# Feed-forward 3x3 convolution: contiguous padded-row reads of the split image, wider PSUM rows, and the matching GELU read and first split

A Trainium2 kernel in raw Bass, reviewed for correctness before it was run.

## The reference

~~~python
import numpy as np
import jax
import jax.numpy as jnp
def _softmax(x, axis=-1):
    return jax.nn.softmax(x, axis=axis)
def _gelu(x):
    return jax.nn.gelu(x, approximate=True)
def _silu(x):
    return jax.nn.silu(x)
def _sigmoid(x):
    return jax.nn.sigmoid(x)
def _layernorm(x, axis=-1, eps=1e-05):
    m = jnp.mean(x, axis=axis, keepdims=True)
    v = jnp.var(x, axis=axis, keepdims=True)
    return (x - m) / jnp.sqrt(v + eps)
def _scatter_add(tgt, idx, src, axis=0):
    return tgt.at[idx].add(src)
def _segment_sum(src, seg, n):
    return jax.ops.segment_sum(src, seg, n)
kernel_name = 'mk_conv_seq_d2_conv_nhwc192_r4_908793'
def setup_inputs(seed: int=0):
    np.random.seed(seed)
    _w = jnp.asarray
    def _rec_inputs():
        import jax
        import jax.numpy as jnp
        _gk = jax.random.key(seed)
        x = -0.000357 + 1 * jax.random.normal(jax.random.fold_in(_gk, 1), (32, 56, 56, 48), jnp.float32)
        return x
    x = _rec_inputs()
    def _L0_conv_setup():
        import jax, jax.numpy as jnp
        import numpy as np
        from jax import lax
        def quick_gelu(x):
            return x * jax.nn.sigmoid(1.702 * x)
        key = jax.random.key(seed)
        ks = jax.random.split(key, 12)
        B, H, W, C, D, M = (32, 56, 56, 48, 16, 8)
        g = lambda k, shape, s: jax.random.normal(k, shape, jnp.float32) * s
        return {'x': jax.random.normal(ks[0], (B, H, W, C), jnp.float32), 'W1': g(ks[1], (16, C), 0.05), 'b1': jnp.zeros((16,), jnp.float32), 'W2': g(ks[2], (16, 16), 0.05), 'b2': jnp.zeros((16,), jnp.float32), 'mask_token': g(ks[3], (M, 16), 0.05), 'Wh': g(ks[4], (D * D * 9, 16), 0.02), 'bh': g(ks[5], (D * D * 9,), 0.02), 'Wd': g(ks[6], (D, C), 0.05), 'bd': jnp.zeros((D,), jnp.float32), 'Wu': g(ks[7], (C, D), 0.02), 'bu': jnp.zeros((C,), jnp.float32)}
    _L0_conv_all = _L0_conv_setup()
    _L0_conv_in = {k: v for k, v in _L0_conv_all.items() if k in ('W1', 'b1', 'W2', 'b2', 'mask_token', 'Wh', 'bh', 'Wd', 'bd', 'Wu', 'bu')}
    del _L0_conv_all
    def _L1_conv_setup():
        import jax, jax.numpy as jnp
        import numpy as np
        B, H, W, C = (32, 56, 56, 48)
        WS, SHIFT, HEADS = (7, 3, 6)
        HEAD_DIM = C // HEADS
        SCALE = 0.17677669529663687
        HIDDEN = 4 * C
        N = WS * WS
        EPS = 0.001
        def _rel_index(ws):
            coords = np.stack(np.meshgrid(np.arange(ws), np.arange(ws), indexing='ij')).reshape(2, -1)
            rel = (coords[:, :, None] - coords[:, None, :]).transpose(1, 2, 0)
            rel[:, :, 0] += ws - 1
            rel[:, :, 1] += ws - 1
            rel[:, :, 0] *= 2 * ws - 1
            return rel.sum(-1)
        def _attn_mask(h, w, ws, ss):
            img = np.zeros((h, w), np.float32)
            cnt = 0
            for hs in (slice(0, -ws), slice(-ws, -ss), slice(-ss, None)):
                for wsl in (slice(0, -ws), slice(-ws, -ss), slice(-ss, None)):
                    img[hs, wsl] = cnt
                    cnt += 1
            win = img.reshape(h // ws, ws, w // ws, ws).transpose(0, 2, 1, 3).reshape(-1, ws * ws)
            diff = win[:, None, :] - win[:, :, None]
            return np.where(diff != 0, -100.0, 0.0).astype(np.float32)
        REL_IDX = jnp.asarray(_rel_index(WS).reshape(-1))
        ATTN_MASK = jnp.asarray(_attn_mask(H, W, WS, SHIFT))
        NW = ATTN_MASK.shape[0]
        def _window_partition(x, ws):
            b, h, w, c = x.shape
            x = x.reshape(b, h // ws, ws, w // ws, ws, c).transpose(0, 1, 3, 2, 4, 5)
            return x.reshape(-1, ws, ws, c)
        def _window_reverse(x, ws, h, w):
            c = x.shape[-1]
            x = x.reshape(-1, h // ws, w // ws, ws, ws, c).transpose(0, 1, 3, 2, 4, 5)
            return x.reshape(-1, h, w, c)
        def _layer_norm(x, g, b):
            mu = jnp.mean(x, axis=-1, keepdims=True)
            var = jnp.var(x, axis=-1, keepdims=True)
            return (x - mu) * jax.lax.rsqrt(var + EPS) * g + b
        def _forward(x, ln1_g, ln1_b, w_qkv, b_qkv, bias_table, w_proj, b_proj, ln2_g, ln2_b, w_ffn1, bn1_scale, bn1_shift, w_ffn2, bn2_scale, bn2_shift):
            shortcut = x
            h = _layer_norm(x, ln1_g, ln1_b)
            h = jnp.roll(h, (-SHIFT, -SHIFT), axis=(1, 2))
            xw = _window_partition(h, WS).reshape(-1, N, C)
            qkv = xw @ w_qkv + b_qkv
            qkv = qkv.reshape(-1, N, 3, HEADS, HEAD_DIM).transpose(2, 0, 3, 1, 4)
            q, k, v = (qkv[0] * SCALE, qkv[1], qkv[2])
            attn = jnp.einsum('whnd,whmd->whnm', q, k)
            rel_bias = bias_table[REL_IDX].reshape(N, N, HEADS).transpose(2, 0, 1)
            attn = attn + rel_bias[None]
            attn = attn.reshape(-1, NW, HEADS, N, N) + ATTN_MASK[None, :, None]
            attn = jax.nn.softmax(attn.reshape(-1, HEADS, N, N), axis=-1)
            o = jnp.einsum('whnm,whmd->whnd', attn, v)
            o = o.transpose(0, 2, 1, 3).reshape(-1, N, C)
            o = o @ w_proj + b_proj
            o = _window_reverse(o.reshape(-1, WS, WS, C), WS, H, W)
            o = jnp.roll(o, (SHIFT, SHIFT), axis=(1, 2))
            x = shortcut + o
            y = _layer_norm(x, ln2_g, ln2_b)
            dn = ('NHWC', 'HWIO', 'NHWC')
            y = jax.lax.conv_general_dilated(y, w_ffn1, (1, 1), 'SAME', dimension_numbers=dn)
            y = y * bn1_scale + bn1_shift
            y = jax.nn.gelu(y, approximate=False)
            y = jax.lax.conv_general_dilated(y, w_ffn2, (1, 1), 'SAME', dimension_numbers=dn)
            y = y * bn2_scale + bn2_shift
            return x + y
        key = jax.random.key(seed)
        ks = jax.random.split(key, 8)
        s = lambda n: 0.02
        return {'x': jax.random.normal(ks[0], (B, H, W, C), jnp.float32), 'ln1_g': jnp.ones((C,), jnp.float32), 'ln1_b': jnp.zeros((C,), jnp.float32), 'w_qkv': jax.random.normal(ks[1], (C, 3 * C), jnp.float32) * C ** (-0.5), 'b_qkv': jnp.zeros((3 * C,), jnp.float32), 'bias_table': jax.random.truncated_normal(ks[2], -2.0, 2.0, ((2 * WS - 1) ** 2, HEADS), jnp.float32) * 0.02, 'w_proj': jax.random.normal(ks[3], (C, C), jnp.float32) * C ** (-0.5), 'b_proj': jnp.zeros((C,), jnp.float32), 'ln2_g': jnp.ones((C,), jnp.float32), 'ln2_b': jnp.zeros((C,), jnp.float32), 'w_ffn1': jax.random.normal(ks[4], (3, 3, C, HIDDEN), jnp.float32) * (9 * C) ** (-0.5), 'bn1_scale': jnp.ones((HIDDEN,), jnp.float32), 'bn1_shift': jnp.zeros((HIDDEN,), jnp.float32), 'w_ffn2': jax.random.normal(ks[5], (1, 1, HIDDEN, C), jnp.float32) * HIDDEN ** (-0.5), 'bn2_scale': jnp.ones((C,), jnp.float32), 'bn2_shift': jnp.zeros((C,), jnp.float32)}
    _L1_conv_all = _L1_conv_setup()
    _L1_conv_in = {k: v for k, v in _L1_conv_all.items() if k in ('ln1_g', 'ln1_b', 'w_qkv', 'b_qkv', 'bias_table', 'w_proj', 'b_proj', 'ln2_g', 'ln2_b', 'w_ffn1', 'bn1_scale', 'bn1_shift', 'w_ffn2', 'bn2_scale', 'bn2_shift')}
    del _L1_conv_all
    return {'x': x, 'L0_conv_W1': _L0_conv_in['W1'], 'L0_conv_b1': _L0_conv_in['b1'], 'L0_conv_W2': _L0_conv_in['W2'], 'L0_conv_b2': _L0_conv_in['b2'], 'L0_conv_mask_token': _L0_conv_in['mask_token'], 'L0_conv_Wh': _L0_conv_in['Wh'], 'L0_conv_bh': _L0_conv_in['bh'], 'L0_conv_Wd': _L0_conv_in['Wd'], 'L0_conv_bd': _L0_conv_in['bd'], 'L0_conv_Wu': _L0_conv_in['Wu'], 'L0_conv_bu': _L0_conv_in['bu'], 'L1_conv_ln1_g': _L1_conv_in['ln1_g'], 'L1_conv_ln1_b': _L1_conv_in['ln1_b'], 'L1_conv_w_qkv': _L1_conv_in['w_qkv'], 'L1_conv_b_qkv': _L1_conv_in['b_qkv'], 'L1_conv_bias_table': _L1_conv_in['bias_table'], 'L1_conv_w_proj': _L1_conv_in['w_proj'], 'L1_conv_b_proj': _L1_conv_in['b_proj'], 'L1_conv_ln2_g': _L1_conv_in['ln2_g'], 'L1_conv_ln2_b': _L1_conv_in['ln2_b'], 'L1_conv_w_ffn1': _L1_conv_in['w_ffn1'], 'L1_conv_bn1_scale': _L1_conv_in['bn1_scale'], 'L1_conv_bn1_shift': _L1_conv_in['bn1_shift'], 'L1_conv_w_ffn2': _L1_conv_in['w_ffn2'], 'L1_conv_bn2_scale': _L1_conv_in['bn2_scale'], 'L1_conv_bn2_shift': _L1_conv_in['bn2_shift']}
def reference(x, L0_conv_W1, L0_conv_b1, L0_conv_W2, L0_conv_b2, L0_conv_mask_token, L0_conv_Wh, L0_conv_bh, L0_conv_Wd, L0_conv_bd, L0_conv_Wu, L0_conv_bu, L1_conv_ln1_g, L1_conv_ln1_b, L1_conv_w_qkv, L1_conv_b_qkv, L1_conv_bias_table, L1_conv_w_proj, L1_conv_b_proj, L1_conv_ln2_g, L1_conv_ln2_b, L1_conv_w_ffn1, L1_conv_bn1_scale, L1_conv_bn1_shift, L1_conv_w_ffn2, L1_conv_bn2_scale, L1_conv_bn2_shift):
    import jax
    import jax.numpy as jnp
    def _L0_conv_ref(x, W1, b1, W2, b2, mask_token, Wh, bh, Wd, bd, Wu, bu):
        import jax, jax.numpy as jnp
        import numpy as np
        from jax import lax
        def quick_gelu(x):
            return x * jax.nn.sigmoid(1.702 * x)
        B, H, W_, C = x.shape
        D = Wd.shape[0]
        M = mask_token.shape[0]
        pf = jax.nn.relu(jnp.einsum('bhwc,kc->bhwk', x, W1) + b1)
        pf = jnp.einsum('bhwk,jk->bhwj', pf, W2) + b2
        mask = jnp.einsum('bhwk,mk->mbhw', pf, mask_token)
        mask = jax.nn.softmax(mask.reshape(M, B, -1), axis=-1).reshape(M, B, H, W_)
        mwf = (mask.sum(0)[..., None] * pf).sum(axis=(1, 2))
        conv_w = (jnp.einsum('bk,ok->bo', mwf, Wh) + bh).reshape(B, D, D, 3, 3)
        xd = jnp.einsum('bhwc,dc->bhwd', x, Wd) + bd
        xp = quick_gelu(xd.transpose(0, 3, 1, 2))
        def conv1(xi, wi):
            return lax.conv_general_dilated(xi[None], wi, (1, 1), [(1, 1), (1, 1)])[0]
        xc = jax.vmap(conv1)(xp, conv_w)
        xd2 = quick_gelu(xc.transpose(0, 2, 3, 1))
        xu = jnp.einsum('bhwd,cd->bhwc', xd2, Wu) + bu
        return xu + x
    def _L1_conv_ref(x, ln1_g, ln1_b, w_qkv, b_qkv, bias_table, w_proj, b_proj, ln2_g, ln2_b, w_ffn1, bn1_scale, bn1_shift, w_ffn2, bn2_scale, bn2_shift):
        import jax, jax.numpy as jnp
        import numpy as np
        B, H, W, C = (32, 56, 56, 48)
        WS, SHIFT, HEADS = (7, 3, 6)
        HEAD_DIM = C // HEADS
        SCALE = 0.17677669529663687
        HIDDEN = 4 * C
        N = WS * WS
        EPS = 0.001
        def _rel_index(ws):
            coords = np.stack(np.meshgrid(np.arange(ws), np.arange(ws), indexing='ij')).reshape(2, -1)
            rel = (coords[:, :, None] - coords[:, None, :]).transpose(1, 2, 0)
            rel[:, :, 0] += ws - 1
            rel[:, :, 1] += ws - 1
            rel[:, :, 0] *= 2 * ws - 1
            return rel.sum(-1)
        def _attn_mask(h, w, ws, ss):
            img = np.zeros((h, w), np.float32)
            cnt = 0
            for hs in (slice(0, -ws), slice(-ws, -ss), slice(-ss, None)):
                for wsl in (slice(0, -ws), slice(-ws, -ss), slice(-ss, None)):
                    img[hs, wsl] = cnt
                    cnt += 1
            win = img.reshape(h // ws, ws, w // ws, ws).transpose(0, 2, 1, 3).reshape(-1, ws * ws)
            diff = win[:, None, :] - win[:, :, None]
            return np.where(diff != 0, -100.0, 0.0).astype(np.float32)
        REL_IDX = jnp.asarray(_rel_index(WS).reshape(-1))
        ATTN_MASK = jnp.asarray(_attn_mask(H, W, WS, SHIFT))
        NW = ATTN_MASK.shape[0]
        def _window_partition(x, ws):
            b, h, w, c = x.shape
            x = x.reshape(b, h // ws, ws, w // ws, ws, c).transpose(0, 1, 3, 2, 4, 5)
            return x.reshape(-1, ws, ws, c)
        def _window_reverse(x, ws, h, w):
            c = x.shape[-1]
            x = x.reshape(-1, h // ws, w // ws, ws, ws, c).transpose(0, 1, 3, 2, 4, 5)
            return x.reshape(-1, h, w, c)
        def _layer_norm(x, g, b):
            mu = jnp.mean(x, axis=-1, keepdims=True)
            var = jnp.var(x, axis=-1, keepdims=True)
            return (x - mu) * jax.lax.rsqrt(var + EPS) * g + b
        def _forward(x, ln1_g, ln1_b, w_qkv, b_qkv, bias_table, w_proj, b_proj, ln2_g, ln2_b, w_ffn1, bn1_scale, bn1_shift, w_ffn2, bn2_scale, bn2_shift):
            shortcut = x
            h = _layer_norm(x, ln1_g, ln1_b)
            h = jnp.roll(h, (-SHIFT, -SHIFT), axis=(1, 2))
            xw = _window_partition(h, WS).reshape(-1, N, C)
            qkv = xw @ w_qkv + b_qkv
            qkv = qkv.reshape(-1, N, 3, HEADS, HEAD_DIM).transpose(2, 0, 3, 1, 4)
            q, k, v = (qkv[0] * SCALE, qkv[1], qkv[2])
            attn = jnp.einsum('whnd,whmd->whnm', q, k)
            rel_bias = bias_table[REL_IDX].reshape(N, N, HEADS).transpose(2, 0, 1)
            attn = attn + rel_bias[None]
            attn = attn.reshape(-1, NW, HEADS, N, N) + ATTN_MASK[None, :, None]
            attn = jax.nn.softmax(attn.reshape(-1, HEADS, N, N), axis=-1)
            o = jnp.einsum('whnm,whmd->whnd', attn, v)
            o = o.transpose(0, 2, 1, 3).reshape(-1, N, C)
            o = o @ w_proj + b_proj
            o = _window_reverse(o.reshape(-1, WS, WS, C), WS, H, W)
            o = jnp.roll(o, (SHIFT, SHIFT), axis=(1, 2))
            x = shortcut + o
            y = _layer_norm(x, ln2_g, ln2_b)
            dn = ('NHWC', 'HWIO', 'NHWC')
            y = jax.lax.conv_general_dilated(y, w_ffn1, (1, 1), 'SAME', dimension_numbers=dn)
            y = y * bn1_scale + bn1_shift
            y = jax.nn.gelu(y, approximate=False)
            y = jax.lax.conv_general_dilated(y, w_ffn2, (1, 1), 'SAME', dimension_numbers=dn)
            y = y * bn2_scale + bn2_shift
            return x + y
        return _forward(x, ln1_g, ln1_b, w_qkv, b_qkv, bias_table, w_proj, b_proj, ln2_g, ln2_b, w_ffn1, bn1_scale, bn1_shift, w_ffn2, bn2_scale, bn2_shift)
    def _gn(v, G=32, eps=1e-05):
        B_, H_, W_, C_ = v.shape
        g = v.reshape(B_, H_, W_, G, C_ // G)
        m = jnp.mean(g, axis=(1, 2, 4), keepdims=True)
        s = jnp.var(g, axis=(1, 2, 4), keepdims=True)
        return ((g - m) / jnp.sqrt(s + eps)).reshape(v.shape)
    def _ln_c(v, eps=1e-06):
        m = jnp.mean(v, axis=-1, keepdims=True)
        s = jnp.var(v, axis=-1, keepdims=True)
        return (v - m) / jnp.sqrt(s + eps)
    def _ln_t(v, eps=1e-05):
        m = jnp.mean(v, axis=-1, keepdims=True)
        s = jnp.var(v, axis=-1, keepdims=True)
        return (v - m) / jnp.sqrt(s + eps)
    def _to_tokens(v):
        B_, H_, W_, C_ = v.shape
        return v.reshape(B_, H_ * W_, C_)
    def _from_tokens(t, like):
        return t.reshape(like.shape)
    x = _L0_conv_ref(x, L0_conv_W1, L0_conv_b1, L0_conv_W2, L0_conv_b2, L0_conv_mask_token, L0_conv_Wh, L0_conv_bh, L0_conv_Wd, L0_conv_bd, L0_conv_Wu, L0_conv_bu)
    x = _L1_conv_ref(x, L1_conv_ln1_g, L1_conv_ln1_b, L1_conv_w_qkv, L1_conv_b_qkv, L1_conv_bias_table, L1_conv_w_proj, L1_conv_b_proj, L1_conv_ln2_g, L1_conv_ln2_b, L1_conv_w_ffn1, L1_conv_bn1_scale, L1_conv_bn1_shift, L1_conv_w_ffn2, L1_conv_bn2_scale, L1_conv_bn2_shift)
    return x
_drawn_inputs = setup_inputs
def setup_inputs(seed=0):
    import zlib
    import numpy as np
    out = dict(_drawn_inputs(seed))
    spreads = {'L0_conv_b1': (0.0, 0.8),
     'L0_conv_b2': (0.0, 0.8),
     'L0_conv_bd': (0.0, 0.8),
     'L0_conv_bu': (0.0, 2.0),
     'L1_conv_ln1_g': (1.0, 0.6),
     'L1_conv_ln1_b': (0.0, 0.8),
     'L1_conv_b_qkv': (0.0, 0.8),
     'L1_conv_b_proj': (0.0, 2.0),
     'L1_conv_ln2_g': (1.0, 0.6),
     'L1_conv_ln2_b': (0.0, 0.8),
     'L1_conv_bn1_scale': (1.0, 0.6),
     'L1_conv_bn1_shift': (0.0, 2.0),
     'L1_conv_bn2_scale': (1.0, 0.6),
     'L1_conv_bn2_shift': (0.0, 2.0)}
    factors = {'L0_conv_W1': 8.0,
     'L0_conv_W2': 8.0,
     'L0_conv_mask_token': 8.0,
     'L0_conv_Wh': 7.467,
     'L0_conv_bh': 32.769,
     'L0_conv_Wd': 8.0,
     'L0_conv_Wu': 7.821,
     'L1_conv_bias_table': 64.0,
     'L1_conv_w_qkv': 8.0,
     'L1_conv_w_proj': 8.0,
     'L1_conv_w_ffn1': 8.0,
     'L1_conv_w_ffn2': 8.0}
    for name, (base, spread) in spreads.items():
        noise = np.random.default_rng([zlib.crc32(name.encode()), seed]).standard_normal(out[name].shape)
        drawn = base * np.exp(spread * noise) if base else spread * noise
        out[name] = jnp.asarray(drawn.astype(out[name].dtype))
    for name, factor in factors.items():
        out[name] = (out[name] * factor).astype(out[name].dtype)
    return out
~~~

## The kernel before

This version passed the check below.

Parts that the change does not touch are left out, as marked.

~~~python
from contextlib import ExitStack
import numpy as np
import concourse.bass as bass
from concourse import mybir
F32 = mybir.dt.float32
F32R = mybir.dt.float32r
ALU = mybir.AluOpType
ACT = mybir.ActivationFunctionType
AX = mybir.AxisListType
B, H, W, C = 32, 56, 56, 48
D, M = 16, 8
WS, SHIFT, HEADS = 7, 3, 6
HD = C // HEADS
HID = 4 * C
N = WS * WS
NWC = W // WS
HW = H * W
SCALE = 0.17677669529663687
EPS = 1e-3
TAPS = 9
GI = 128 // D
PAIRS = GI // 2
GROUPS = B // GI
P1 = 2 * C
R1 = 8
T1 = R1 * W
C1 = H // R1
FIRST = 2
STORES = 5
BO = 64
PP = BO + C
T2 = WS * W
RC = H // WS
CHUNKS = RC * B // 2
OP = BO + C + HEADS
HN = HEADS * N
DUOS = NWC // 2
YW = W + 2
TY = WS * YW
XP = W + SHIFT
class Pack:
    def __init__(self, shapes):
        self.place, self.width = {}, 0
        for name, (rows, cols) in shapes.items():
            self.place[name] = (rows, self.width, cols)
            self.width += cols
    def at(self, tile, name):
        rows, start, cols = self.place[name]
        return tile[0:rows, start:start + cols]
    def filled(self, arrays):
        out = np.zeros((128, self.width), np.float32)
        for name, (rows, start, cols) in self.place.items():
            out[0:rows, start:start + cols] = arrays[name].reshape(rows, cols)
        return out
PACK1 = Pack({
    "w1d": (P1, 4 * D), "w2": (128, 128), "mt": (128, GI * M),
    "wh": (128, 2 * TAPS * D), "bh": (D, TAPS * D), "wu": (128, PAIRS * P1),
    "b1": (128, 1), "b2": (128, 1), "bd": (128, 1), "bu": (P1, 1),
    "same_image": (GI * M, 128), "same_k": (128, 128), "image": (128, GI), "ci": (128, 2 * D),
    "spread_ci": (D, 128),
})
PACK2 = Pack({
    "wq": (PP, PP), "wk": (PP, PP), "wv": (PP, 2 * C), "wvd": (PP, PP), "wp": (PP, PP),
    "g1": (PP, 1), "be1": (PP, 1), "bq": (PP, 1), "bk": (PP, 1), "bv": (PP, 1), "bp": (PP, 1),
    "g2": (PP, 1), "be2": (PP, 1), "rel": (2 * N, HN), "masked": (2 * N, 4 * N),
    "center": (PP, PP), "sum": (PP, PP), "head": (PP, HEADS), "eps": (PP, 1),
    "couple": (2 * N, 2), "vones": (2 * N, HEADS // 2 * HEADS), "den": (OP, PP),
    "ident": (2 * N, 2 * N),
})
PACK3 = Pack({
    "wa": (128, 3 * HID), "wb": (PP, HID), "wf2": (HID // 2, 2 * C),
    "s1": (HID // 2, 2), "t1": (HID // 2, 2), "s2": (C, 1), "t2": (C, 1),
})
def layer0(nc, x, pack, x1s):
    ctx = ExitStack()
    with ctx:
        def sb(name, shape, dtype=F32):
            return ctx.enter_context(nc.sbuf_tensor(name, shape, dtype))
        def sem(name):
            return ctx.enter_context(nc.semaphore(name))
        cw = sb("cw1", [128, PACK1.width])
        xt = [sb(f"xt{k}", [P1, PAIRS, HW]) for k in range(2)]
        hidden = sb("hidden", [128, 2, T1])
        feat = sb("feat", [128, HW])
        mask = sb("mask", [GI * M, HW])
        mid = sb("mid", [128, 2, T1])
        down_hi = sb("down_hi", [128, H + 2, W + 2], F32R)
        down_lo = sb("down_lo", [128, H + 2, W + 2], F32R)
        conv_hi, conv_lo = sb("conv_hi", [128, 2, T1], F32R), sb("conv_lo", [128, 2, T1], F32R)
        cw_hi, cw_lo = sb("cw_hi", [128, TAPS, D], F32R), sb("cw_lo", [128, TAPS, D], F32R)
        cwt_hi = sb("cwt_hi", [128, TAPS, GI, D], F32R)
# ... lines 92 to 103 left out
        ps = [ctx.enter_context(nc.psum_tensor(f"pa{i}", [128, 512], F32)) for i in range(8)]
# ... lines 105 to 119 left out
        def w(name):
            return PACK1.at(cw, name)
        wh = w("wh").rearrange("c (s n) -> c s n", s=2)
        ci = w("ci").rearrange("c (s n) -> c s n", s=2)
        def cols(c):
            return slice(c * T1, (c + 1) * T1)
        block = ctx.enter_context(nc.Block())
        @block.sync
        def _(sp):
            sp.dma_start(cw[:, :], pack).then_inc(weights_in, 16)
            def load(k, g):
                for part, signal in ((slice(0, FIRST * T1), x_in[k]), (slice(FIRST * T1, HW), x_rest_in[k])):
                    for p in range(PAIRS):
                        sp.dma_start(xt[k][:, p, part], x[bass.ds((g * PAIRS + p) * P1, P1), part]).then_inc(signal, 16)
# ... lines 134 to 157 left out
        def _(pool):
# ... lines 159 to 161 left out
            with pool.Fori(0, GROUPS) as g:
                for c in range(C1):
                    inner = (slice(None), slice(1 + c * R1, 1 + (c + 1) * R1), slice(1, 1 + W))
                    pool.wait_ge(down_hi_set, g * C1 + c + 1)
                    pool.tensor_tensor(down_lo[inner], mid[:, c % 2, :].rearrange("q (r n) -> q r n", r=R1), down_hi[inner],
                                       ALU.subtract).then_inc(down_split, 1)
                for c in range(C1):
# ... lines 169 to 172 left out
        def _(pe):
            pe.wait_ge(weights_in, 16)
            pe.wait_ge(wu_set, 1)
            with pe.Fori(0, GROUPS // 2) as gg:
                for k in range(2):
                    g = gg * 2 + k
                    pe.wait_ge(x_in[k], gg * (PAIRS * 16) + PAIRS * 16)
                    for c in range(C1 + 2):
                        if c == FIRST:
                            pe.wait_ge(x_rest_in[k], gg * (PAIRS * 16) + PAIRS * 16)
                        if c < C1:
                            if c == 1:
                                pe.wait_ge(x1_done, g * (C1 * PAIRS) + 1)
                            for p in range(PAIRS):
                                if c >= 2 and p % 2 == 0:
                                    pe.wait_ge(relu_done, (g * C1 + c - 2) * 2 + p // 2 + 1)
                                mm = pe.matmul(ps[2 * (c % 2) + p // 2][64 * (p % 2):64 * (p % 2) + 64, 0:T1],
                                               w("w1d"), xt[k][:, p, cols(c)], start=True, stop=True)
                                if p % 2 == 1:
                                    mm.then_inc(in_mm, 1)
                        if 1 <= c <= C1:
                            pe.wait_ge(relu_done, (g * C1 + c) * 2)
                            if c >= 3:
                                pe.wait_ge(feat_done, g * C1 + c - 2)
                            pe.matmul(ps[4 + (c - 1) % 2][:, 0:T1], w("w2"), hidden[:, (c - 1) % 2, :],
                                      start=True, stop=True).then_inc(w2_done, 1)
                        if c >= 2:
                            pe.wait_ge(feat_done, g * C1 + c - 1)
                            if c >= 4:
                                pe.wait_ge(logit_done, g * C1 + c - 3)
                            pe.matmul(ps[6 + c % 2][0:GI * M, 0:T1], w("mt"), feat[:, cols(c - 2)],
                                      start=True, stop=True).then_inc(mt_done, 1)
                    pe.wait_ge(msel_done, g + 1)
                    for c in range(C1):
                        if c >= 2:
                            pe.wait_ge(part_done, g * C1 + c - 1)
                        pe.matmul(ps[6 + c % 2][:, 0:T1], msel[:, :], mask[:, cols(c)],
                                  start=True, stop=True).then_inc(msum_done, 1)
                    pe.wait_ge(mdiag_done, g + 1)
                    pe.matmul(ps[4][:, 0:GI], w("same_k"), mdiag[:, :], start=True, stop=True).then_inc(rep_done, 1)
                    pe.wait_ge(mrep_done, 2 * g + 2)
                    for s in range(2):
                        pe.matmul(ps[5][:, 0:TAPS * D], mrep[:, s, :, :].rearrange("q i c -> q (i c)"), wh[:, s, :],
                                  start=s == 0, stop=False)
                    pe.matmul(ps[5][:, 0:TAPS * D], w("spread_ci"), w("bh"), start=False, stop=True).then_inc(cw_done, 1)
                    pe.wait_ge(cwt_hi_set, g + 1)
                    pe.wait_ge(down_split, g * C1 + C1)
                    for c in range(C1 + 1):
                        if c < C1:
                            if c >= 2:
                                pe.wait_ge(gelu_done, g * C1 + c - 1)
                            for i, (weights, image) in enumerate(((cwt_hi, down_hi), (cwt_hi, down_lo), (cwt_lo, down_hi))):
                                if c == 0 and i == 2:
                                    pe.wait_ge(cwt_set, g + 1)
                                for t in range(TAPS):
                                    mm = pe.matmul(ps[c % 2][:, 0:T1], weights[:, t, :, :].rearrange("q i c -> q (i c)"),
                                                   image[:, c * R1 + t // 3:c * R1 + t // 3 + R1, t % 3:t % 3 + W],
                                                   start=i == 0 and t == 0, stop=i == 2 and t == TAPS - 1)
                            mm.then_inc(conv_done, 1)
                        if c >= 1:
                            pe.wait_ge(conv_split, g * C1 + c)
                            for p in range(PAIRS):
                                if c >= 2:
                                    pe.wait_ge(x1_done, (g * C1 + c - 2) * PAIRS + p + 2)
                                rows = slice(p * P1, (p + 1) * P1)
                                for i, (weights, image) in enumerate(((wu_hi, conv_hi), (wu_lo, conv_hi), (wu_hi, conv_lo))):
                                    mm = pe.matmul(ps[2 + p][0:P1, 0:T1], weights[:, rows], image[:, (c - 1) % 2, :],
                                                   start=i == 0, stop=i == 2)
                                mm.then_inc(up_done, 1)
        @block.scalar
        def _(act):
            act.wait_ge(weights_in, 16)
            act.wait_ge(pad_zero, 1)
            with act.Fori(0, GROUPS // 2) as gg:
                for k in range(2):
                    g = gg * 2 + k
                    for c in range(C1 + 1):
                        if c < C1:
                            if c >= 2:
                                act.wait_ge(down_split, g * C1 + c - 1)
                            for q in range(2):
                                act.wait_ge(in_mm, (g * C1 + c) * 2 + q + 1)
                                for i in range(2):
                                    rows = slice(64 * q + 32 * i, 64 * q + 32 * i + 32)
                                    ins = act.activation(mid[rows, c % 2, :], ps[2 * (c % 2) + q][64 * i + 32:64 * i + 64, 0:T1],
                                                         ACT.Gelu_apprx_sigmoid, bias=w("bd")[rows, :])
                                ins.then_inc(down_done, 1)
                            act.wait_ge(down_done, (g * C1 + c) * 2 + 2)
                            act.activation(down_hi[:, 1 + c * R1:1 + (c + 1) * R1, 1:1 + W],
                                           mid[:, c % 2, :].rearrange("q (r n) -> q r n", r=R1), ACT.Copy).then_inc(down_hi_set, 1)
                        if c >= 1:
                            act.wait_ge(w2_done, g * C1 + c)
                            act.activation(feat[:, cols(c - 1)], ps[4 + (c - 1) % 2][:, 0:T1], ACT.Identity,
                                           bias=w("b2")).then_inc(feat_done, 1)
                    act.wait_ge(nmax_done, g + 1)
                    act.activation(mask[:, :], mask[:, :], ACT.Exp, bias=nmax[:, :],
                                   accum_out=lsum[:, :]).then_inc(exp_done, 1)
                    for c in range(C1):
                        act.wait_ge(conv_done, g * C1 + c + 1)
                        if c >= 2:
                            act.wait_ge(up_done, (g * C1 + c - 1) * PAIRS)
                        act.activation(mid[:, c % 2, :], ps[c % 2][:, 0:T1], ACT.Gelu_apprx_sigmoid).then_inc(gelu_done, 1)
                        act.wait_ge(gelu_done, g * C1 + c + 1)
                        act.activation(conv_hi[:, c % 2, :], mid[:, c % 2, :], ACT.Copy).then_inc(conv_hi_set, 1)
# ... lines 277 to 345 left out
def attention(nc, x1s, pack, x2s, ys):
    ctx = ExitStack()
    with ctx:
        def sb(name, shape, dtype=F32):
            return ctx.enter_context(nc.sbuf_tensor(name, shape, dtype))
        def sem(name):
            return ctx.enter_context(nc.semaphore(name))
# ... lines 353 to 380 left out
        ps_s = [ctx.enter_context(nc.psum_tensor(f"ps_s{i}", [128, 512], F32)) for i in range(3)]
        ps_t = ctx.enter_context(nc.psum_tensor("ps_t", [128, 2, 512], F32))
        ps_o = ctx.enter_context(nc.psum_tensor("ps_o", [128, 512], F32))
        ps_m = [ctx.enter_context(nc.psum_tensor(f"ps_m{i}", [128, 512], F32)) for i in range(2)]
# ... lines 385 to 534 left out
        def _(pe):
# ... lines 536 to 564 left out
            def values(n, d, a):
# ... lines 566 to 577 left out
                mm.then_inc(pv_mm, 1)
            def misc(bank, lhs, rhs, signal):
                pe.matmul(ps_m[bank][0:PP, 0:T2], lhs, rhs, start=True, stop=True).then_inc(signal, 1)
            def sum_squares(bank, hi, lo, signal):
                pe.matmul(ps_m[bank][0:PP, 0:T2], sum_r[:, :], hi[:, :], start=True, stop=False)
                pe.matmul(ps_m[bank][0:PP, 0:T2], sum_r[:, :], lo[:, :], start=False, stop=True).then_inc(signal, 1)
            def center(n, a):
                pe.wait_ge(wrapped, n + 1)
# ... lines 586 to 592 left out
            def keys(n):
                misc(0, wks[:, :], h[:, :, 0, :], k_mm)
            def value_rows(n, half):
                if half == 0:
                    pe.wait_ge(h_twice, n + 1)
# ... lines 598 to 686 left out
        def _(act):
# ... lines 688 to 706 left out
            def queries(n, a):
# ... lines 708 to 710 left out
                for i in range(2):
                    rows = slice(BO * i, BO * i + C)
                    act.activation(qbd[a][rows, :, i * N:(i + 1) * N], ps_m[1][rows, 0:T2].rearrange("c (w k) -> c w k", w=NWC),
                                   ACT.Identity, bias=bqs[rows, :]).then_inc(q_set, 1)
            def keys(n):
                act.wait_ge(k_mm, n + 1)
                if at_edges(n)[1]:
                    act.wait_ge(kex_set, n * NWC)
                act.activation(ks[:, :, :], ps_m[0][0:PP, 0:T2].rearrange("c (w k) -> c w k", w=NWC),
                               ACT.Identity, bias=bks[:, :]).then_inc(k_set, 1)
            def outputs(n, half, a):
                act.wait_ge(pv_mm, n * DUOS + 2 * half + 2)
                for i, rows in enumerate((slice(0, BO), slice(BO, OP))):
                    ins = act.activation(
                        osb[a][rows, :, half * 4 * WS:(half + 1) * 4 * WS].rearrange("c r (w k) -> c w r k", w=4),
                        ps_o[rows, 0:4 * OP].rearrange("c (w n) -> c w n", w=4)[:, :, i * N:(i + 1) * N].rearrange(
                            "c w (r k) -> c w r k", r=WS), ACT.Copy)
                ins.then_inc(o_set, 1)
# ... lines 729 to 823 left out
        def _(dve):
# ... lines 825 to 882 left out
            def residual_in(n, a):
# ... lines 884 to 886 left out
                dve.tensor_scalar(xres[a][:, :, :], xin[a][:, :, SHIFT:XP], bps[:, 0:1], None, op0=ALU.add).then_inc(xres_set, 1)
            def value_rows(n, half, a):
                dve.wait_ge(v_mm, n * 2 + half + 1)
                if half == 0 and at_edges(n)[0]:
                    dve.wait_ge(pv_mm, n * DUOS - DUOS)
                rows = ps_m[1 - half][0:2 * N, 0:4 * 2 * C].rearrange("q (w i c) -> q w i c", w=4, i=2)
                to = vex[a][:, half * 4:half * 4 + 4, :, :]
                for head in range(HEADS):
                    own = slice(head * HD, (head + 1) * HD)
                    ins = dve.tensor_scalar(
                        to[:, :, head // 2, 0:2 * BO].rearrange("q w (i c) -> q w i c", i=2)[:, :, :, own],
                        rows[:, :, :, own], w("couple")[:, head % 2:head % 2 + 1], None, op0=ALU.mult)
                ins.then_inc(v_set, 1)
            def y_affine(n, a):
# ... lines 901 to 919 left out
                    value_rows(n + 1, 1, 1 - a)
                if before:
                    residual(n - 1, m - 1 + a, 1 - a)
                if after:
                    residual_in(n + 1, 1 - a)
            normalize(0)
            residual_in(0, 0)
            dve.wait_ge(vones_set, 1)
            value_rows(0, 0, 0)
            value_rows(0, 1, 0)
            body.engine = dve
            each_chunk(body)
            n = CHUNKS - 1
            y_affine(n - 1, 0)
            residual(n, CHUNKS // 2 - 1, 1)
            y_affine(n, 1)
def feed_forward(nc, x2s, ys, pack, out):
    ctx = ExitStack()
    with ctx:
        def sb(name, shape, dtype=F32):
            return ctx.enter_context(nc.sbuf_tensor(name, shape, dtype))
        def sem(name):
            return ctx.enter_context(nc.semaphore(name))
        half = HID // 2
        rest = 128 - 2 * C
        slots = 4
        first_rows = 2 * R1
        cw = sb("cw3", [128, PACK3.width])
        wa_hi, wa_lo = sb("wa_hi", [128, 3 * HID], F32R), sb("wa_lo", [128, 3 * HID], F32R)
        wb_hi, wb_lo = sb("wb_hi", [PP, HID], F32R), sb("wb_lo", [PP, HID], F32R)
        wf_hi, wf_lo = sb("wf_hi", [half, 2 * C], F32R), sb("wf_lo", [half, 2 * C], F32R)
        ya = sb("ya", [128, H * YW])
        yb = sb("yb", [BO, H * YW])
        ya_hi = [sb(f"ya_hi{a}", [128, H * YW], F32R) for a in range(2)]
        ya_lo = [sb(f"ya_lo{a}", [128, H * YW], F32R) for a in range(2)]
        yb_sp = [sb(f"yb_sp{a}", [PP, H * YW], F32R) for a in range(2)]
        xr = [sb(f"xr{a}", [C, HW]) for a in range(2)]
        hid = sb("hid", [half, slots, T1])
        hid_hi, hid_lo = sb("hid_hi", [half, slots, T1], F32R), sb("hid_lo", [half, slots, T1], F32R)
        ps_h = [ctx.enter_context(nc.psum_tensor(f"ps_h{i}", [128, 512], F32)) for i in range(slots)]
        ps_f = [ctx.enter_context(nc.psum_tensor(f"ps_f{i}", [128, 512], F32)) for i in range(2)]
        weights_in, ya_zeroed, yb_zeroed = sem("ff_weights_in"), sem("ya_zeroed"), sem("yb_zeroed")
        w_hi_set, w_lo_set = sem("w_hi_set"), sem("w_lo_set")
        ya_in, yb_in = sem("ya_in"), sem("yb_in")
        x2_in = [sem(f"x2_in{a}") for a in range(2)]
        out_done = [sem(f"out_done{a}") for a in range(2)]
        ya_hi_set, yb_hi_set, y_lo_set = sem("ya_hi_set"), sem("yb_hi_set"), sem("y_lo_set")
        first_hi_set, first_lo_set = sem("first_hi_set"), sem("first_lo_set")
        h_mm, gelu_done, f_mm, shift_added, result = sem("h_mm"), sem("ff_gelu_done"), sem("f_mm"), sem("shift_added"), sem("result")
        hid_hi_set, hid_lo_set = sem("hid_hi_set"), sem("hid_lo_set")
        Y_DMAS, X_DMAS = 9, 3
        def w(name):
            return PACK3.at(cw, name)
        def by_column(tile):
            return tile[:, :].rearrange("q (k m) -> q k m", k=3)
        block = ctx.enter_context(nc.Block())
        @block.sync
        def _(sp):
            sp.dma_start(cw[:, :], pack).then_inc(weights_in, 16)
            def load_rows(pair, a, tile, first, channels, shift, move, signal):
                count = channels.stop - channels.start
                src = ys[:, pair, a * C + channels.start:a * C + channels.stop, :]
                mid = (RC - 1) * WS
                to = (SHIFT + 1 - shift) * YW - move
                sp.dma_start(tile[first:first + count, to:to + mid * YW].rearrange("c (n t) -> c n t", n=RC - 1),
                             src[0:RC - 1, :, :].rearrange("n c t -> c n t")).then_inc(signal, 16)
                low = H - SHIFT - mid - (1 if shift == 0 else 0)
                to += mid * YW
                sp.dma_start(tile[first:first + count, to:to + low * YW], src[RC - 1, :, 0:low * YW]).then_inc(signal, 16)
                skip = 1 if shift == 2 else 0
                start = (H - SHIFT - mid + skip) * YW + move
                size = (SHIFT - skip) * YW - move
                to = (skip + 1 - shift) * YW
                sp.dma_start(tile[first:first + count, to:to + size], src[RC - 1, :, start:start + size]).then_inc(signal, 16)
            def load_ya(pair, a):
                load_rows(pair, a, ya, 0, slice(0, C), 0, 0, ya_in)
                load_rows(pair, a, ya, C, slice(0, C), 1, 0, ya_in)
                load_rows(pair, a, ya, 2 * C, slice(0, rest), 2, 0, ya_in)
            def load_yb(pair, a):
                for kw in range(3):
                    load_rows(pair, a, yb, kw * (C - rest), slice(rest, C), 2, kw, yb_in)
            def load_x(pair, a):
                src = x2s[:, pair, a * C:(a + 1) * C, :]
# ... lines 1003 to 1013 left out
            sp.wait_ge(y_lo_set, 2)
            load_ya(0, 1)
            load_yb(0, 1)
            with sp.Fori(0, B // 2 - 1) as m:
                for a in range(2):
                    image = m * 2 + a
                    sp.wait_ge(y_lo_set, image * 2 + 4)
                    load_ya(m + 1, a)
                    load_yb(m + 1, a)
                    sp.wait_ge(result, image * C1 + C1)
                    sp.dma_start(out[image, :, :], xr[a][:, :]).then_inc(out_done[a], 16)
                    sp.wait_ge(out_done[a], m * 16 + 16)
                    load_x(m + 1, a)
            for a in range(2):
                sp.wait_ge(result, (B - 2 + a) * C1 + C1)
                sp.dma_start(out[B - 2 + a, :, :], xr[a][:, :]).then_inc(out_done[a], 16)
            for a in range(2):
                sp.wait_ge(out_done[a], B // 2 * 16)
        @block.gpsimd
        def _(pool):
            for row in (0, H - 1):
                ins = pool.memset(ya[:, row * YW:(row + 1) * YW], 0.0)
            ins.then_inc(ya_zeroed, 1)
            def images(m):
                for U in range(4 * C1):
                    pool.wait_ge(hid_hi_set, m * (4 * C1) + U + 1)
                    pool.tensor_tensor(hid_lo[:, U % slots, :], hid[:, U % slots, :], hid_hi[:, U % slots, :],
                                       ALU.subtract).then_inc(hid_lo_set, 1)
            with pool.Fori(0, B // 2) as m:
                images(m)
        @block.tensor
        def _(pe):
            def convolve(bank, a, c, k):
                rows = slice(c * R1, (c + 1) * R1)
                hidden = slice(k * half, (k + 1) * half)
                def pixels(tile, kw):
                    return tile.rearrange("q (r n) -> q r n", r=H)[:, rows, kw:kw + W]
                for kw in range(3):
                    for i, (weights, image) in enumerate(((wa_hi, ya_hi), (wa_hi, ya_lo), (wa_lo, ya_hi))):
                        pe.matmul(ps_h[bank][0:half, 0:T1], by_column(weights)[:, kw, hidden],
                                  pixels(image[a][:, :], kw), start=kw == 0 and i == 0, stop=False)
                pe.matmul(ps_h[bank][0:half, 0:T1], wb_hi[:, hidden], pixels(yb_sp[a][:, :], 0), start=False, stop=False)
                pe.matmul(ps_h[bank][0:half, 0:T1], wb_lo[:, hidden], pixels(yb_sp[a][:, :], 0),
                          start=False, stop=True).then_inc(h_mm, 1)
            def feed_back(t, T):
                pe.wait_ge(hid_lo_set, 2 * t + 2)
                if not isinstance(t, int) or t >= 2:
                    pe.wait_ge(result, t - 1)
                for k in range(2):
                    slot, m = (2 * T + k) % slots, slice(k * C, (k + 1) * C)
                    for i, (weights, hidden) in enumerate(((wf_hi, hid_hi), (wf_lo, hid_hi), (wf_hi, hid_lo))):
                        mm = pe.matmul(ps_f[T % 2][0:C, 0:T1], weights[:, m], hidden[:, slot, :],
                                       start=k == 0 and i == 0, stop=k == 1 and i == 2)
                mm.then_inc(f_mm, 1)
            def images(m):
                for a in range(2):
                    start = isinstance(m, int) and a == 0
                    if start:
                        pe.wait_ge(first_lo_set, 2)
                    else:
                        pe.wait_ge(y_lo_set, m * 4 + a * 2 + 2)
                    for c in range(C1):
                        if start and c == first_rows // R1:
                            pe.wait_ge(y_lo_set, 2)
                        T = a * C1 + c
                        t = m * (2 * C1) + T
                        for k in range(2):
                            if not isinstance(m, int) or t * 2 + k >= slots:
                                pe.wait_ge(gelu_done, t * 2 + k - slots + 1)
                            convolve((2 * T + k) % slots, a, c, k)
                        if not isinstance(m, int) or t >= 1:
                            feed_back(t - 1, (T - 1) % (2 * C1))
            pe.wait_ge(w_lo_set, 3)
            images(0)
            with pe.Fori(1, B // 2) as m:
                images(m)
            feed_back(B * C1 - 1, 2 * C1 - 1)
        @block.scalar
        def _(act):
            def images(m):
                for U in range(4 * C1):
                    u = m * (4 * C1) + U
                    act.wait_ge(h_mm, u + 1)
                    if not isinstance(m, int) or u >= slots:
                        act.wait_ge(f_mm, m * (2 * C1) + (U - slots) // 2 + 1)
                    act.activation(hid[:, U % slots, :], ps_h[U % slots][0:half, 0:T1], ACT.Gelu,
                                   bias=w("t1")[:, U % 2:U % 2 + 1], scale=w("s1")[:, U % 2:U % 2 + 1]).then_inc(gelu_done, 1)
                    act.wait_ge(gelu_done, u + 1)
                    act.activation(hid_hi[:, U % slots, :], hid[:, U % slots, :], ACT.Copy).then_inc(hid_hi_set, 1)
            act.wait_ge(weights_in, 16)
            images(0)
            with act.Fori(1, B // 2) as m:
                images(m)
        @block.vector
        def _(dve):
            dve.memset(yb[:, (H - 1) * YW - 2:], 0.0)
            dve.memset(yb[BO // 2:BO, 0:(H - 1) * YW - 2], 0.0).then_inc(yb_zeroed, 1)
            dve.wait_ge(weights_in, 16)
            dve.tensor_copy(wa_hi[:, :], w("wa")).then_inc(w_hi_set, 1)
            dve.tensor_copy(wb_hi[:, :], w("wb")).then_inc(w_hi_set, 1)
            dve.tensor_copy(wf_hi[:, :], w("wf2")).then_inc(w_hi_set, 1)
            dve.wait_ge(w_hi_set, 3)
            dve.tensor_tensor(wf_lo[:, :], w("wf2"), wf_hi[:, :], ALU.subtract).then_inc(w_lo_set, 1)
            dve.tensor_tensor(wa_lo[:, :], w("wa"), wa_hi[:, :], ALU.subtract).then_inc(w_lo_set, 1)
            dve.tensor_tensor(wb_lo[:, :], w("wb"), wb_hi[:, :], ALU.subtract).then_inc(w_lo_set, 1)
            def split_hi_a(a, px, signal):
                return dve.tensor_copy(ya_hi[a][:, px], ya[:, px]).then_inc(signal, 1)
            def split_hi_b(a, px, signal):
                return dve.tensor_copy(yb_sp[a][0:BO, px], yb[:, px]).then_inc(signal, 1)
            def split_lo_a(a, px, signal):
                return dve.tensor_tensor(ya_lo[a][:, px], ya[:, px], ya_hi[a][:, px], ALU.subtract).then_inc(signal, 1)
            def split_lo_b(a, px, signal):
                return dve.tensor_tensor(yb_sp[a][BO:PP, px], yb[0:C, px], yb_sp[a][0:C, px], ALU.subtract).then_inc(signal, 1)
            def split(image, a, step, px=slice(0, H * YW)):
                if step == 0:
                    dve.wait_ge(ya_in, image * (Y_DMAS * 16) + Y_DMAS * 16)
                    split_hi_a(a, px, ya_hi_set)
                elif step == 1:
                    dve.wait_ge(yb_in, image * (Y_DMAS * 16) + Y_DMAS * 16)
                    split_hi_b(a, px, yb_hi_set)
                elif step == 2:
                    dve.wait_ge(ya_hi_set, image + 1)
                    split_lo_a(a, px, y_lo_set)
                else:
                    dve.wait_ge(yb_hi_set, image + 1)
                    split_lo_b(a, px, y_lo_set)
            def add_shift(m, a):
                dve.wait_ge(x2_in[a], m * (X_DMAS * 16) + X_DMAS * 16)
                dve.tensor_scalar(xr[a][:, :], xr[a][:, :], w("t2"), None, op0=ALU.add).then_inc(shift_added, 1)
            def image_done(m, a, split_next):
                image = m * 2 + a
                dve.wait_ge(shift_added, image + 1)
                for c in range(C1):
                    dve.wait_ge(f_mm, image * C1 + c + 1)
                    cols = slice(c * T1, (c + 1) * T1)
                    dve.scalar_tensor_tensor(out=xr[a][:, cols], in0=ps_f[(a * C1 + c) % 2][0:C, 0:T1], scalar=w("s2"),
                                             in1=xr[a][:, cols], op0=ALU.mult, op1=ALU.add).then_inc(result, 1)
                    if split_next and 1 <= c <= 4:
                        split(image + 1, 1 - a, c - 1)
            first, others = slice(0, first_rows * YW), slice(first_rows * YW, H * YW)
            dve.wait_ge(ya_in, Y_DMAS * 16)
            split_hi_a(0, first, first_hi_set)
            dve.wait_ge(first_hi_set, 1)
            split_lo_a(0, first, first_lo_set)
            dve.wait_ge(yb_in, Y_DMAS * 16)
            split_hi_b(0, first, first_hi_set)
            dve.wait_ge(first_hi_set, 2)
            split_lo_b(0, first, first_lo_set)
            for step in range(4):
                split(0, 0, step, others)
            with dve.Fori(0, B // 2 - 1) as m:
                for a in range(2):
                    add_shift(m, a)
                    image_done(m, a, True)
            for a in range(2):
                add_shift(B // 2 - 1, a)
                image_done(B // 2 - 1, a, a == 0)
def program(nc, x, pack1, pack2, pack3, out):
    scratch = (RC, B // 2, 2 * C, T2)
    x1s = nc.dram_tensor("x1_chunks", scratch, F32, kind="Internal").ap()
    x2s = nc.dram_tensor("x2_chunks", scratch, F32, kind="Internal").ap()
    ys = nc.dram_tensor("y_chunks", (RC, B // 2, 2 * C, TY), F32, kind="Internal").ap()
    def chunks(s):
        return s.rearrange("n p c t -> (n p) c t")
    layer0(nc, x, pack1, x1s)
    attention(nc, chunks(x1s), pack2, chunks(x2s), chunks(ys))
    feed_forward(nc, x2s, ys, pack3, out)
def packed_layer0(W1, b1, W2, b2, mask_token, Wh, bh, Wd, bd, Wu, bu):
    w1d = np.zeros((2, C, 2, 2, D), np.float32)
    wu = np.zeros((GI, D, PAIRS, 2, C), np.float32)
    w2 = np.zeros((GI, D, GI, D), np.float32)
    mt = np.zeros((GI, D, GI, M), np.float32)
    for i in range(GI):
# ... lines 1187 to 1198 left out
    spread = np.tile(np.eye(D, dtype=np.float32), (1, GI))
    return PACK1.filled({
        "w1d": w1d, "w2": w2, "mt": mt, "wh": wh, "bh": bht, "wu": wu,
        "b1": np.tile(b1, GI), "b2": np.tile(b2, GI), "bd": np.tile(bd, GI), "bu": np.tile(bu, 2),
# ... lines 1203 to 1205 left out
def both(v):
    out = np.zeros((PP,) + v.shape[1:], np.float32)
    out[0:C] = v
    out[BO:PP] = v
    return out
def diagonal(v):
    out = np.zeros((PP, PP), np.float32)
    out[0:C, 0:C] = v
    out[BO:PP, BO:PP] = v
    return out
def packed_attention(ln1_g, ln1_b, w_qkv, b_qkv, bias_table, w_proj, b_proj, ln2_g, ln2_b):
    r, c = (v.reshape(-1) for v in np.meshgrid(np.arange(WS), np.arange(WS), indexing="ij"))
# ... lines 1218 to 1235 left out
    den[C, C:BO] = 1
    third = [slice(i * C, (i + 1) * C) for i in range(3)]
    return PACK2.filled({
        "wq": diagonal(w_qkv[:, third[0]]), "wk": diagonal(w_qkv[:, third[1]]), "wv": wv,
        "wvd": diagonal(w_qkv[:, third[2]]), "wp": diagonal(w_proj),
# ... lines 1241 to 1247 left out
def packed_feed_forward(w_ffn1, bn1_scale, bn1_shift, w_ffn2, bn2_scale, bn2_shift):
    rest = 128 - 2 * C
    half = HID // 2
    taps = w_ffn1.transpose(1, 0, 2, 3)
    wa = taps.reshape(3, 3 * C, HID)[:, 0:128].transpose(1, 0, 2)
    wb = both(taps[:, 2, rest:].reshape(C, HID))
    wf2 = w_ffn2.reshape(2, half, C).transpose(1, 0, 2)
    return PACK3.filled({
        "wa": wa, "wb": wb, "wf2": wf2, "s1": bn1_scale.reshape(2, half).T, "t1": bn1_shift.reshape(2, half).T,
        "s2": bn2_scale, "t2": bn2_shift,
    })
def kernel(x, **weights):
    import concourse.bacc as bacc
    from concourse.bass_utils import run_bass_kernel_spmd
    a = {name: np.asarray(v) for name, v in weights.items()}
    def take(prefix, *names):
        return [a[prefix + name] for name in names]
    arrays = {
        "x": np.ascontiguousarray(np.asarray(x).reshape(B, HW, C).transpose(0, 2, 1)).reshape(B * C, HW),
# ... lines 1267 to 1271 left out
    }
    nc = bacc.Bacc("TRN2", target_bir_lowering=False, num_devices=1)
    aps = [nc.dram_tensor(name, v.shape, F32, kind="ExternalInput").ap() for name, v in arrays.items()]
    out = nc.dram_tensor("out", (B, C, HW), F32, kind="ExternalOutput").ap()
    program(nc, *aps, out)
    result = run_bass_kernel_spmd(nc, [arrays], core_ids=[0])
    return np.ascontiguousarray(result.results[0]["out"].transpose(0, 2, 1)).reshape(B, H, W, C)
~~~

## The change

The convolution matmuls now read each eight-row chunk of the image as one contiguous run of `TC = R1 * YW` = 464 elements, shifted by `kw`, in place of an eight-row strided window of 56 columns. The two extra columns per row land in PSUM and are dropped when the GELU reads only `0:W` of each row. Two zeroed columns are added to the end of `ya_hi` and `ya_lo`, so the last chunk's shifted run stays inside the tile. The first partial split grows by two columns to cover the shifted run of the second chunk.

~~~diff
--- before.py
+++ after.py
@@ -36,8 +36,9 @@
 HN = HEADS * N
 DUOS = NWC // 2
 YW = W + 2
 TY = WS * YW
+TC = R1 * YW
 XP = W + SHIFT
 class Pack:
     def __init__(self, shapes):
         self.place, self.width = {}, 0
@@ -949,10 +950,10 @@
         wb_hi, wb_lo = sb("wb_hi", [PP, HID], F32R), sb("wb_lo", [PP, HID], F32R)
         wf_hi, wf_lo = sb("wf_hi", [half, 2 * C], F32R), sb("wf_lo", [half, 2 * C], F32R)
         ya = sb("ya", [128, H * YW])
         yb = sb("yb", [BO, H * YW])
-        ya_hi = [sb(f"ya_hi{a}", [128, H * YW], F32R) for a in range(2)]
-        ya_lo = [sb(f"ya_lo{a}", [128, H * YW], F32R) for a in range(2)]
+        ya_hi = [sb(f"ya_hi{a}", [128, H * YW + 2], F32R) for a in range(2)]
+        ya_lo = [sb(f"ya_lo{a}", [128, H * YW + 2], F32R) for a in range(2)]
         yb_sp = [sb(f"yb_sp{a}", [PP, H * YW], F32R) for a in range(2)]
         xr = [sb(f"xr{a}", [C, HW]) for a in range(2)]
         hid = sb("hid", [half, slots, T1])
         hid_hi, hid_lo = sb("hid_hi", [half, slots, T1], F32R), sb("hid_lo", [half, slots, T1], F32R)
@@ -1043,18 +1044,17 @@
                 images(m)
         @block.tensor
         def _(pe):
             def convolve(bank, a, c, k):
-                rows = slice(c * R1, (c + 1) * R1)
                 hidden = slice(k * half, (k + 1) * half)
                 def pixels(tile, kw):
-                    return tile.rearrange("q (r n) -> q r n", r=H)[:, rows, kw:kw + W]
+                    return tile[:, c * TC + kw:(c + 1) * TC + kw]
                 for kw in range(3):
                     for i, (weights, image) in enumerate(((wa_hi, ya_hi), (wa_hi, ya_lo), (wa_lo, ya_hi))):
-                        pe.matmul(ps_h[bank][0:half, 0:T1], by_column(weights)[:, kw, hidden],
+                        pe.matmul(ps_h[bank][0:half, 0:TC], by_column(weights)[:, kw, hidden],
                                   pixels(image[a][:, :], kw), start=kw == 0 and i == 0, stop=False)
-                pe.matmul(ps_h[bank][0:half, 0:T1], wb_hi[:, hidden], pixels(yb_sp[a][:, :], 0), start=False, stop=False)
-                pe.matmul(ps_h[bank][0:half, 0:T1], wb_lo[:, hidden], pixels(yb_sp[a][:, :], 0),
+                pe.matmul(ps_h[bank][0:half, 0:TC], wb_hi[:, hidden], pixels(yb_sp[a][:, :], 0), start=False, stop=False)
+                pe.matmul(ps_h[bank][0:half, 0:TC], wb_lo[:, hidden], pixels(yb_sp[a][:, :], 0),
                           start=False, stop=True).then_inc(h_mm, 1)
             def feed_back(t, T):
                 pe.wait_ge(hid_lo_set, 2 * t + 2)
                 if not isinstance(t, int) or t >= 2:
@@ -1095,9 +1095,10 @@
                     u = m * (4 * C1) + U
                     act.wait_ge(h_mm, u + 1)
                     if not isinstance(m, int) or u >= slots:
                         act.wait_ge(f_mm, m * (2 * C1) + (U - slots) // 2 + 1)
-                    act.activation(hid[:, U % slots, :], ps_h[U % slots][0:half, 0:T1], ACT.Gelu,
+                    act.activation(hid[:, U % slots, :].rearrange("q (r n) -> q r n", r=R1),
+                                   ps_h[U % slots][0:half, 0:TC].rearrange("q (r n) -> q r n", r=R1)[:, :, 0:W], ACT.Gelu,
                                    bias=w("t1")[:, U % 2:U % 2 + 1], scale=w("s1")[:, U % 2:U % 2 + 1]).then_inc(gelu_done, 1)
                     act.wait_ge(gelu_done, u + 1)
                     act.activation(hid_hi[:, U % slots, :], hid[:, U % slots, :], ACT.Copy).then_inc(hid_hi_set, 1)
             act.wait_ge(weights_in, 16)
@@ -1106,8 +1107,11 @@
                 images(m)
         @block.vector
         def _(dve):
             dve.memset(yb[:, (H - 1) * YW - 2:], 0.0)
+            for a in range(2):
+                dve.memset(ya_hi[a][:, H * YW:].bitcast(F32), 0.0)
+                dve.memset(ya_lo[a][:, H * YW:].bitcast(F32), 0.0)
             dve.memset(yb[BO // 2:BO, 0:(H - 1) * YW - 2], 0.0).then_inc(yb_zeroed, 1)
             dve.wait_ge(weights_in, 16)
             dve.tensor_copy(wa_hi[:, :], w("wa")).then_inc(w_hi_set, 1)
             dve.tensor_copy(wb_hi[:, :], w("wb")).then_inc(w_hi_set, 1)
@@ -1149,9 +1153,9 @@
                     dve.scalar_tensor_tensor(out=xr[a][:, cols], in0=ps_f[(a * C1 + c) % 2][0:C, 0:T1], scalar=w("s2"),
                                              in1=xr[a][:, cols], op0=ALU.mult, op1=ALU.add).then_inc(result, 1)
                     if split_next and 1 <= c <= 4:
                         split(image + 1, 1 - a, c - 1)
-            first, others = slice(0, first_rows * YW), slice(first_rows * YW, H * YW)
+            first, others = slice(0, first_rows * YW + 2), slice(first_rows * YW + 2, H * YW)
             dve.wait_ge(ya_in, Y_DMAS * 16)
             split_hi_a(0, first, first_hi_set)
             dve.wait_ge(first_hi_set, 1)
             split_lo_a(0, first, first_lo_set)
~~~

## The check

The check is the build for the chip, then a run in the instruction-level simulator with its race detector on. The run must end, and the outputs must be finite and agree with the reference within bounds. The ways it can end:

A. it passes
B. a data race: two accesses to the same memory (SBUF, PSUM or DRAM) that nothing orders, a PSUM bank conflict among them
C. a semaphore race: a wait that different increments can meet, or an increment or clear that is not ordered with a wait and can change what the wait sees
D. deadlock or hang: instructions wait on each other for ever, whether the build finds the cycle, the simulator stops, or the run times out
E. NaN or inf turns up in an output or on the way
F. wrong values: finite, but they differ from the reference by more than the check allows
G. a read of memory that was never written or still holds another tile's data, or an access out of bounds
H. the build refuses the kernel: no space, an operand or instruction that the hardware rules do not allow, or a check of the builder such as low-precision accumulation
I. the chip stops the program with an error

## The review, before the run

**Index map and bounds.** An output at row r, column n of chunk c reads flat position c·464 + r·58 + n + kw. For n < 56 and kw ≤ 2, n + kw ≤ 57, so every kept output reads the same element as before. Columns 56 and 57 wrap into the next row. The highest read is c = 6, kw = 2: 2786 to 3250, exactly the new width `H * YW + 2`. `yb_sp` is read only with kw = 0 and ends at 3248, its own width.

**PSUM.** The output is 464 fp32 columns, and one bank holds 512. All eleven matmuls of a group write the same `[0:half, 0:TC]`, with `start` only on the first, so no accumulation covers a different range. ACT reads `[:, :, 0:W]` of the (8, 58) view and writes an (8, 56) view of the 448-wide slot, so the shapes match. Bank reuse is still held by `pe.wait_ge(gelu_done, t * 2 + k - slots + 1)`, and increments per unit are unchanged.

**Newly read data in `yb_sp`.** Columns 56 and 57 of each row were not read by the matmul before.
- For tap kw, the three DMAs into `yb` cover 0 to 116−kw, then to 2958−kw, then to 3190−kw.
- The memset covers 3188 to 3248 on all partitions, so nothing is unwritten even at kw = 2.
- Partitions 48 to 63 are zero from the second memset.
- The splits already copied the full width, so the extra PSUM columns are finite.

**Pad columns.** DVE memsets 3248 to 3250 of both copies of `ya_hi` and `ya_lo`. The splits stop at `H * YW`, so the pads are written once. The pad memsets carry no increment of their own.
- PE first reads a pad at c = 6, after `pe.wait_ge(y_lo_set, 2)` for image 0 and `y_lo_set` ≥ 4 for image 1. Those increments come from later DVE instructions.
- The passing version already relies on this in-order completion. The first `yb` memset also has no increment, and the kw = 0 DMA overwrites its columns 3188 to 3190 behind `yb_zeroed` alone. `value_rows` likewise issues six writes and signals only the last.

**First partial split.** PE starts chunks 0 and 1 after `first_lo_set` reaches 2. Chunk 1 with kw = 2 reads up to 928 + 2 = 930. `first` is now 0 to 930 and `others` starts at 930, so no concurrent write touches what PE reads. `yb_sp` needs only 928. Chunk 2 waits for `y_lo_set`. Without the `+ 2` this would be a race; the added text closes it.

**Reuse across images.** `split(image + 1, 1 - a, c - 1)` begins after `f_mm` has passed chunk 1 of the current image. PE has then finished every convolution of the previous image, which used buffer `1 - a`. The wider reads stay inside one image's buffer, so this holds.

**Semaphores.** No increment or wait was added or removed. `yb_zeroed`, `first_hi_set`, `first_lo_set` and `y_lo_set` count as before, so no new deadlock or shared increment appears.

**Space and operands.** The feed-forward tensors total about 161 KB per partition, including 32 bytes for the pads. This is below the roughly 208 KiB usable that the Trainium skill's SBUF page gives. Odd fp32 start offsets were already used with kw = 1.

**Numerics.** The kept outputs use the same products in the same order.

**Least trusted place.** `dve.memset(ya_hi[a][:, H * YW:].bitcast(F32), 0.0)` writes F32 into a tile that a float32r matmul reads. A builder check that wants every float32r operand written as float32r could object. Layer 0 must zero the borders of its float32r `down_hi` somehow, as `pad_zero` suggests, but those lines are not shown. Zero is exact in either format.

Chances: A 89%, B 3%, C 1%, D 1%, E 1%, F 1%, G 1%, H 3%, I 0%.

Forecast: A

## The result

The version passed the check. It also gave the right result on a Trainium2 chip.

## An earlier try

An earlier version of this change failed with a data race:

~~~text
RaceCondition: Single-core race (core 0)
READ(ya_hi0) without proper synchronization with prior op WRITE(ya_hi0) which is DVE instruction #4699, but this READ is only synchronized with DVE instructions through #4698.
Prior Instruction I-7088 : DVE TensorCopy wait:S[ya_in]>=144 out=[dt.float32r@ya_hi0_set+928:[[3250, 128], [1, 2320]]] in=[dt.float32@ya_set+928:[[3248, 128], [1, 2320]]]  update:S[ya_hi_set]++1
Current Instruction I-5663 :  PE Matmult out=[dt.float32@ps_h2_set:[[512, 96], [1, 464]]] in=[dt.float32r@ya_hi0_set+465:[[3250, 128], [1, 464]], dt.float32r@wa_hi_set+192:[[576, 128], [1, 96]]] start_tensor_calc=False stop_tensor_calc=False tile_size=(128, 128) tile_position=(0, 0) 
~~~

From that version to this one:

~~~diff
--- before.py
+++ after.py
@@ -1148,19 +1148,19 @@
                 image = m * 2 + a
                 dve.wait_ge(shift_added, image + 1)
                 for c in range(C1):
                     dve.wait_ge(f_mm, image * C1 + c + 1)
                     cols = slice(c * T1, (c + 1) * T1)
                     dve.scalar_tensor_tensor(out=xr[a][:, cols], in0=ps_f[(a * C1 + c) % 2][0:C, 0:T1], scalar=w("s2"),
                                              in1=xr[a][:, cols], op0=ALU.mult, op1=ALU.add).then_inc(result, 1)
                     if split_next and 1 <= c <= 4:
                         split(image + 1, 1 - a, c - 1)
-            first, others = slice(0, first_rows * YW), slice(first_rows * YW, H * YW)
+            first, others = slice(0, first_rows * YW + 2), slice(first_rows * YW + 2, H * YW)
             dve.wait_ge(ya_in, Y_DMAS * 16)
             split_hi_a(0, first, first_hi_set)
             dve.wait_ge(first_hi_set, 1)
             split_lo_a(0, first, first_lo_set)
             dve.wait_ge(yb_in, Y_DMAS * 16)
             split_hi_b(0, first, first_hi_set)
             dve.wait_ge(first_hi_set, 2)
             split_lo_b(0, first, first_lo_set)
             for step in range(4):
~~~

## Which parts matter

Each of these was run through the same check:

- the change without its part at lines 1047 to 1056 (from `rows = slice(c * R1, (c + 1) * R1)`) of the kernel before: was refused by the build ("ValueError: Cannot solve for n in group ["r", "n"]. input_dims = [["q"], ["r", "n"]], input_shape = [128, 3250], assignments = {"r": 56} /   line 1088, in _: images(0) /   line 1084, in images: convolve((2 * T + k) % slots, a, c, k)")
- the change without its part at lines 1110 to 1110 (from `dve.memset(yb[BO // 2:BO, 0:(H - 1) * YW - 2], 0.0).then_inc(yb_zeroed`) of the kernel before: read memory that it had not written, or went out of bounds ("RuntimeError: Attempt to read data for sbuf tensor ya_hi0 (id: 91) accessed memory that's potentially conflicting with /   - kex0 (line 351, ")

## Why

The change trades a strided read for a contiguous one that covers more elements than before. It holds because every element in the wider footprint lies inside its tile, is written, and is ordered before the matmul that reads it. Kept outputs see the same operands.

**Kept values.** Output (r, n) of chunk c reads `c * TC + r * 58 + n + kw`. GELU takes `[:, :, 0:W]`, so n ≤ 55 and n + kw ≤ 57, which stays in the row. Columns 56 and 57 are the only ones that wrap, and they are dropped. All eleven matmuls of a group write `0:TC`, 464 of the bank's 512 fp32 columns, and only the first has `start`.

**The first partial split.** This was the riskiest place. PE enters chunks 0 and 1 after `pe.wait_ge(first_lo_set, 2)`. That wait covers only `first`; `y_lo_set` is awaited at `c == first_rows // R1`, which is chunk 2.
- Chunk 1 starts at 464. With kw = 1 it reads 465 to 928 inclusive, and with kw = 2 it reads 466 to 929.
- The earlier try kept `first` at `first_rows * YW` = 928 columns, so element 928 belonged to `others`.
- Its race report shows both sides: a DVE copy writing `ya_hi0_set+928` for 2320 elements, and a matmul reading 464 elements from `ya_hi0_set+465`. They share element 928.
- With `first_rows * YW + 2`, `first` ends at 930, exactly past the kw = 2 read.

In chunk 1, element 928 feeds only row 7, column 57 (kw = 1) and column 56 (kw = 2), both dropped outputs. The highest element behind a kept output there is 927. The detector judges the access and not the use of the value.

**The end of the tile.** Chunk 6 with kw = 2 reads up to 3250, past `H * YW` = 3248. The tiles are two columns wider, and DVE zeroes those columns in all four.
- Without the memsets the run stopped on a read of `ya_hi0` that accessed memory "potentially conflicting with" `kex0`. Widening the tile alone is therefore not enough: nothing else writes the pads.
- The pad memsets signal nothing themselves, but they precede every DVE increment that PE waits on. The race text, "only synchronized with DVE instructions through #4698", shows that the detector counts a wait as covering earlier DVE instructions.

**The view.** With the tile 3250 wide, the old `rearrange(..., r=H)` cannot divide by 56. The run without the new `pixels` was refused by the build for that reason. The old view of the tile's whole width cannot be kept once the tile is widened.

**`yb_sp`.** It is read only with kw = 0, ends at 3248 and needs no pad. Its first split needs 928 columns. Its formerly unread columns come through the splits from `yb`, which the DMAs and the two `yb` memsets fill; no DMA writes partitions 48 to 63, so there the memsets alone do.

**Not settled.** Keeping the flat read without the wider tiles is not run, nor is leaving out the ACT part alone. By the indices, reading `0:T1` as packed rows would mix in wrapped columns and give wrong values. No timing is shown, so whether the contiguous read is faster is open.

## On a chip

The version gave the right result on a Trainium2 chip, but the pads, and in chunk 1 the two extra columns of `first`, reach only dropped outputs, so by the code that run could not have exposed a wrong order of those reads or a wrong value in the pads. The VectorE page of the Trainium skill says that back-to-back instructions on that engine do not by themselves make written data visible. The order of the unsignalled pad memsets therefore rests on the simulator's accounting, not on the chip result.

## The review in hindsight

The forecast was right. The deciding step was "Chunk 1 with kw = 2 reads up to 928 + 2 = 930", set against the end of `first`, together with "Without the `+ 2` this would be a race". The earlier try failed on exactly that boundary, first at kw = 1. The bounds step, "exactly the new width `H * YW + 2`", and the check that the pads are written by DVE also match the runs.

The place it trusted least, a float32r tile zeroed through `.bitcast(F32)`, was fairly marked as open, and the build accepted it. The review did not say that the contested reads feed only dropped columns, which would have shown that such a slip can appear as a race or an unwritten read without any wrong output. That is an omission, not an error.

## What to carry to other kernels

When a strided read is turned into a contiguous one, recompute the footprint of every read, including elements whose results are thrown away: the simulator checks accesses, not whether the value is used. Compare the new last element with the tile's width, with what has been written, and with the boundary of any partial write that a reader waits on separately. When a tile is widened for padding, also find every view that divides its width.
